# A change to a kernel

A Trainium2 kernel in raw Bass for eight cores. Each change is traced through the code before it is run; then its result is given, and at the end why.

## The inputs

From the reference program:

~~~python
kernel_name = 'mk_xattn_ffn_d2_seqx_r8_77def8'
~~~

The reference program's inputs, by name, type and shape, before any split over the cores:

~~~text
x: float32 [4, 512, 128]
ctx_1024: float32 [4, 32, 128]
mask_BxS2_bk0: bool [4, 32]
L0_xattn_qkv_w: float32 [384, 128]
L0_xattn_qkv_b: float32 [384]
L0_xattn_sa_out_w: float32 [128, 128]
L0_xattn_sa_out_b: float32 [128]
L0_xattn_in_proj_w: float32 [384, 128]
L0_xattn_in_proj_b: float32 [384]
L0_xattn_mha_out_w: float32 [128, 128]
L0_xattn_mha_out_b: float32 [128]
L0_xattn_lin1_w: float32 [512, 128]
L0_xattn_lin1_b: float32 [512]
L0_xattn_lin2_w: float32 [128, 512]
L0_xattn_lin2_b: float32 [128]
L0_xattn_ln1_g: float32 [128]
L0_xattn_ln1_b: float32 [128]
L0_xattn_ln2_g: float32 [128]
L0_xattn_ln2_b: float32 [128]
L0_xattn_ln3_g: float32 [128]
L0_xattn_ln3_b: float32 [128]
L0_ffn_gate_w: float32 [128, 8]
L0_ffn_gate_b: float32 [8]
L0_ffn_w1: float32 [8, 128, 128]
L0_ffn_b1: float32 [8, 128]
L0_ffn_w2: float32 [8, 128, 128]
L0_ffn_b2: float32 [8, 128]
L1_xattn_ln_x_w: float32 [128]
L1_xattn_ln_x_b: float32 [128]
L1_xattn_ln_l_w: float32 [128]
L1_xattn_ln_l_b: float32 [128]
L1_xattn_Wq: float32 [128, 512]
L1_xattn_Wkv: float32 [128, 1024]
L1_xattn_q_scale: float32 [64]
L1_xattn_k_scale: float32 [64]
L1_xattn_Wo: float32 [512, 128]
L1_xattn_ln_o_w: float32 [128]
L1_xattn_ln_o_b: float32 [128]
L1_ffn_gate_weight: float32 [32, 128]
L1_ffn_e_score_correction_bias: float32 [32]
L1_ffn_experts_gate_up: float32 [32, 128, 128]
L1_ffn_experts_down: float32 [32, 128, 64]
L1_ffn_shared_gate_w: float32 [128, 128]
L1_ffn_shared_up_w: float32 [128, 128]
L1_ffn_shared_down_w: float32 [128, 128]
~~~

## The kernel

This version passes the check below. Parts that the changes do not touch are left out, as marked.

~~~python
from contextlib import ExitStack
import concourse.bass as bass
from concourse import mybir
F32, F16, U8 = mybir.dt.float32, mybir.dt.float16, mybir.dt.uint8
ALU = mybir.AluOpType
ACT = mybir.ActivationFunctionType
AX = mybir.AxisListType
P = 128
CORES, B, S, M = 8, 4, 512, 32
HALVES = CORES // B
SH = S // HALVES
NT = SH // P
KT = S // P
H0, D0 = 8, 16
FF = 512
FC = FF // P
# ... lines 17 to 20 left out
HG = P // M
# ... lines 22 to 29 left out
EPS = 1e-5
# ... lines 31 to 35 left out
WS = 2.0 ** 10
AS = 2.0 ** 6
DS = 1.0 / (WS * AS)
QS = 2.0 ** 8
KS = 2.0 ** 5
PARTS = 2
# ... lines 42 to 60 stand in the diff
ITEMS = [("ctx", 0, 0)] + [("own", h, kp) for kp in range(KT // 2) for h in range(H1)]
FIRST_ITEMS = 1 + H1
LAG = 2
OF_GROUP = [[n for n, i in enumerate(ITEMS) if i[0] == "own" and i[1] // HG == g] for g in range(GROUPS)]
GROUP_START, GROUP_END = [z[0] for z in OF_GROUP], [z[-1] for z in OF_GROUP]
DV = D1 + 1
SLOTS = 3
SIM_BANK = [n % 2 if n < FIRST_ITEMS else n % 3 for n in range(len(ITEMS))]
def last_user(slots, n):
# ... lines 70 to 99 stand in the diff
    late.down/2 late.gate_up/11 late.weigh/4 late.down/3 late.gate_up/12 late.weigh/5 late.down/4 late.gate_up/13
    late.weigh/6 late.down/5 late.gate_up/14 late.weigh/7 late.down/6 late.gate_up/15 late.weigh/8 late.down/7
    late.gate_up/16 late.weigh/9 late.down/8 late.weigh/10 late.down/9 late.weigh/11 late.down/10 late.weigh/12
    late.down/11 late.weigh/13 late.down/12 late.weigh/14 late.weigh/15 late.turned late.down/13 late.ffn_back
"""
def steps(text):
    out = []
    for word in text.split():
        stream, step = word.split(".")
        name, *k = step.split("/")
        k = tuple(int(z) for z in k)
        of = {"own": OWN, "other": OTHER, "late": LATE, "set": SETUP}[stream]
# ... lines 112 to 118 stand in the diff
def offsets(cols):
    at, out = 0, {}
    for name, n in cols:
        out[name] = (at, n)
        at += n
    return out
def named(step):
    return step if isinstance(step, tuple) else (step, 0)
def two_layer_kernel(nc, x, ctx_in, ctxT_in, mask, slabs_in, rows, b2_in, sel0_in, sel1_in, out):
    with ExitStack() as stack:
        def sb(name, shape, dt=F32):
            return stack.enter_context(nc.sbuf_tensor("s_" + name, shape, dt))
        def sem(name):
            return stack.enter_context(nc.semaphore(name))
        def per_half(name):
            return [sem(f"{name}_{s}") for s in ("own", "other")]
        def per_stream(name):
            return [sem(f"{name}_{s}") for s in ("own", "other", "late")]
# ... lines 137 to 140 left out
        nrm = sb("nrm", [P, 3, SH])
        feat = sb("feat", [P, 3, SH])
        stat = sb("stat", [P, 3, NT, 6])
        mv = sb("mv", [P, 3, NT, 2])
        ve, rstd = sb("ve", [P, 3, NT]), sb("rstd", [P, 3, NT])
# ... lines 146 to 183 left out
        slab = [gbuf[:, PIECE:] if s is SLAB_G else sb("slab%d" % k, [P, width(s)])[:, :] for k, s in enumerate(SLABS)]
        RW = sb("RW", [P, width(ROWS)])
        where = {name: slab[k][:, at:at + n] for k, s in enumerate(SLABS) for name, (at, n) in offsets(s).items()}
        row = {name: RW[:, at:at + n] for name, (at, n) in offsets(ROWS).items()}
        def W(name, k=None, n=P):
            return where[name] if k is None else where[name][:, k * n:(k + 1) * n]
        def piece16(piece, part):
            _, _, _, cols = PIECES[piece]
            at = 2 * PIECE * piece + part * cols
            return gbuf[:, :].bitcast(F16)[:, at:at + cols]
# ... lines 194 to 198 left out
        ident = W("ident")
        id16 = sb("id16", [P, P], F16)
        b2 = sb("b2", [PARTS * E0, P])
        b2p, b2_low = sb("b2p", [P, P], F16), sb("b2_low", [PARTS * E0, P], F16)
        sel0 = sb("sel0", [P, E0 * P], F16)
# ... lines 204 to 221 stand in the diff
        kc16 = arow[:, 0, :].bitcast(F16).rearrange("p (h d) -> p h d", h=H1)
        kc = sb("kc", [P, H1, P], F16)
        q16 = sb("q16", [P, NT, H1, 2 * D1], F16)
        fu_homes = [slab[IN_E][:, :], hT[:, :, :, :].rearrange("p h j s -> p (h j s)"),
# ... lines 226 to 232 left out
        shift, mb = sb("shift", [P, 1]), sb("mb", [P, 1])
        PS = stack.enter_context(nc.psum_tensor("PS", [P, 8, 512], F32))
        TR, RS, SA, SB_ = 0, 1, 2, 3
        def bank(hf, which):
# ... lines 237 to 243 stand in the diff
        OUT_TURN, LAST_TURN = bank(1, SB_), [bank(1, SB_), bank(1, SA)]
        WO_PS = [bank(0, RS), bank(0, TR)]
        GATE_PS, UP_PS = [bank(0, SA), bank(0, SB_)], [bank(0, RS), bank(1, TR)]
        WEIGHT_PS, FFN_T, FFN_PS = [bank(1, SA), bank(1, SB_)], bank(0, TR), [bank(1, RS), bank(1, TR)]
        def both(src, k):
            return src[:, (k % 2) * SH:(k % 2 + 1) * SH]
        def one(src):
            return src[:, 0:SH]
        def out_turn(g, t, q):
            return LAST_TURN[t][:, q * P:(q + 1) * P] if g == GROUPS - 1 else both(OUT_TURN, q)[:, t * P:(t + 1) * P]
        x_loaded = per_half("x_loaded")
# ... lines 255 to 262 stand in the diff
            "qkv0_psum", "qk0_ready", "vp_ready", "id_ready", "b2_ready", "shift_ready"))
        ctx1_psum, kc_copied, ssc_ready, rnc_ready, kc16_ready, kc_ready, vc_ready, vc_ones, vt_ones = (
            sem(n) for n in ("ctx1_psum", "kc_copied", "ssc_ready", "rnc_ready", "kc16_ready", "kc_ready",
                             "vc_ready", "vc_ones", "vt_ones"))
# ... lines 267 to 273 stand in the diff
        split_ready = sem("split_ready")
        xb_ready, prod_psum = per_half("xb_ready"), per_stream("prod_psum")
        attn0_psum, attn0_dve, attn0_act = (per_half(n) for n in (
            "attn0_psum", "attn0_dve", "attn0_act"))
        SCORES, TURNED = 1, 2
        CENTRED, PROBS_READY = 1, 2
        EXPED, PT0_READY, PT1_READY = 1, 2, 3
        GATE, WEIGHTS = 1, 2
        lin1_psum, hid_act, hid_dve = per_half("lin1_psum"), per_half("hid_act"), per_half("hid_dve")
        gate_psum = per_stream("gate_psum")
        comb_ready, combT_ready = sem("comb_ready"), sem("combT_ready")
        h_psum, relu_ready, down_done, gate_read, summed = (per_half(n) for n in (
            "h_psum", "relu_ready", "down_done", "gate_read", "summed"))
        k_psum, sqk_ready, ssk_ready, rnk_ready, k_scaled, k_high, k_low, kT_psum, kA_ready, v_psum, v_ready = (
            per_half(n) for n in ("k_psum", "sqk_ready", "ssk_ready", "rnk_ready", "k_scaled", "k_high", "k_low",
                                  "kT_psum", "kA_ready", "v_psum", "v_ready"))
        q_psum, sqq_ready, ssq_ready, rnq_ready, q_used, q_high, q_low, qT_psum, qT_ready, qB_ready = (
            sem(n) for n in (
            "q_psum", "sqq_ready", "ssq_ready", "rnq_ready", "q_used", "q_high", "q_low", "qT_psum", "qT_ready",
                             "qB_ready"))
        sim_psum, exp_done, pv_done, group_psum, arow_ready, aT_psum, aT_ready, sig_ready = (sem(n) for n in (
            "sim_psum", "exp_done", "pv_done", "group_psum", "arow_ready", "aT_psum", "aT_ready", "sig_ready"))
        lno_ready, b2_split, idle_ready = (sem(n) for n in ("lno_ready", "b2_split", "idle_ready"))
        g_psum, u_psum, w1_psum, silu_ready, u_copied, early_gated, u_gated, act_ready, ffn_psum, y_ready = (
            sem(n) for n in ("g_psum", "u_psum", "w1_psum", "silu_ready", "u_copied", "early_gated", "u_gated",
# ... lines 299 to 305 stand in the diff
        def up_free(p):
            return (u_copied, p + 1) if p < EARLY else (u_gated, p - EARLY + 1)
        block = stack.enter_context(nc.Block())
        def tile(t):
            return slice(t * P, (t + 1) * P)
        @block.sync
        def _(sp):
# ... lines 313 to 318 stand in the diff
            for k in (IN_K, IN_F, IN_E):
                sp.dma_start(slab[k], slabs_in[k]).then_inc(slab_in[k], 16)
            sp.wait_ge(zeroed, 2)
            sp.dma_start(sel0[0:PARTS * E0, :], sel0_in).then_inc(small_in, 16)
            sp.dma_start(b2[:, :], b2_in).then_inc(small_in, 16)
            sp.dma_start(maskb[:, :], mask).then_inc(small_in, 16)
            sp.dma_start(slab[IN_G], slabs_in[IN_G]).then_inc(slab_in[IN_G], 16)
            sp.dma_start(sel1[0:PARTS * E1, :], sel1_in).then_inc(small_in, 16)
            sp.dma_start(slab[IN_D], slabs_in[IN_D]).then_inc(slab_in[IN_D], 16)
            sp.wait_ge(b2_split, 1)
            sp.dma_start(b2p[E0:PARTS * E0, :], b2_low[E0:PARTS * E0, :]).then_inc(b2_ready, 16)
            for t in range(NT):
                sp.wait_ge(y_ready, t + 1)
                sp.dma_start(out.rearrange("(p t) f -> p t f", p=P)[:, t, :], Y[:, tile(t)]).then_inc(stored, 16)
            sp.wait_ge(stored, NT * 16)
        SMALL_IN = 64
# ... lines 335 to 344 stand in the diff
                    last = nc.tensor.transpose(to[:, h, :], src[:, h, :], id16[:, :])
                return last
            def mm3(dst, stat_parts, mov_parts):
                mm(dst, stat_parts[0], mov_parts[0], start=True, stop=False)
                mm(dst, stat_parts[0], mov_parts[1], start=False, stop=False)
# ... lines 350 to 368 stand in the diff
                    mm(bank(1, SA)[:, 0:M], W("wkT"), ctxT[:, :], start=True, stop=True)
                    mm(bank(1, SA)[:, M:2 * M], W("wvT"), ctxT[:, :], start=True, stop=True).then_inc(kv0_psum, 1)
                elif name == "ctx_turn":
                    pe.wait_ge(slab_in[IN_I], 16)
                    pe.wait_ge(ctx_nrm_ready, 1)
# ... lines 374 to 435 stand in the diff
                    if h == OTHER:
                        pe.wait_ge(vc_ready, 1)
                    for g in range(2):
# ... lines 439 to 442 left out
                elif name == "ca":
                    pe.wait_ge(vp_ready, 1)
                    rows_product([feat[:, h, :]] + [both(pT[:, h, :], g) for g in range(2)],
# ... lines 446 to 465 stand in the diff
                elif name == "gate0":
                    pe.wait_ge(feat_ready[h], 4)
                    for t in range(NT):
# ... lines 469 to 471 left out
                elif name == "hidden":
                    if k == 0:
                        pe.wait_ge(slab_in[IN_E], 16)
                    if k >= 2:
                        pe.wait_ge(relu_ready[h], k - 1)
                    mm(one(bank(h, EXPERT[k % 2])), W("w1", k), feat[:, h, :], start=True, stop=True).then_inc(h_psum[h], 1)
                elif name == "out":
# ... lines 479 to 485 left out
                    dst = bank(h, EXPERT_OUT[k % 2])
# ... lines 487 to 494 left out
                elif name in ("k_rows", "v_rows", "q_rows"):
                    nm, done = {"k_rows": ("Wk", k_psum[h]), "v_rows": ("Wv", v_psum[h]), "q_rows": ("Wq", q_psum)}[name]
                    pe.wait_ge(feat_ready[h], 5)
                    for t in range(NT):
                        if name == "v_rows":
                            pe.wait_ge(k_scaled[h], t + 1)
                        dst = bank(h, (RS, TR)[t] if name == "q_rows" else (SA, SB_)[t])
# ... lines 502 to 549 left out
            def late(step):
                name, k = named(step)
                if name == "attn":
# ... lines 553 to 565 left out
                    if k < len(ITEMS):
# ... lines 567 to 570 left out
                        for j in range(2):
                            dst = both(SIM[SIM_BANK[k]], j)
# ... lines 573 to 601 left out
                elif name == "comb1_turn":
                    pe.wait_ge(comb_ready, 1)
                    dst = bank(0, TR).bitcast(F16)
# ... lines 605 to 647 left out
        def _(act):
            def copy(dst, src, scale=1.0):
                return nc.scalar.activation(dst, src, ACT.Copy, scale=scale)
            def affine(dst, src, scale, bias):
                return nc.scalar.activation(dst, src, ACT.Identity, bias=bias, scale=scale)
            def set_up(name, piece=None):
                if name == "ctx_turn":
                    act.wait_ge(slab_in[IN_A], 16)
                    act.wait_ge(ctxT_psum, 1)
                    src = bank(0, SB_)[:, 0:M].unsqueeze(1).broadcast_to([P, HG, M])
                    affine(ctx_nT[:, :, :], src, W("lnx_w"), W("lnx_b")).then_inc(ctx_feat, 1)
# ... lines 659 to 665 stand in the diff
                    copy(kcf, bank(1, SA)).then_inc(kc_copied, 1)
# ... lines 667 to 678 stand in the diff
                    act.wait_ge(nrmT_psum[h], 1)
                    copy(feat[:, h, :], bank(h, TR)[:, 0:SH]).then_inc(feat_ready[h], 1)
                elif name in ("n1_turn", "n2_turn"):
                    n = 2 if name == "n1_turn" else 3
# ... lines 683 to 689 stand in the diff
                elif name == "probs_turn":
                    act.wait_ge(attn0_psum[h], TURNED)
                    for g in range(2):
                        copy(both(pT[:, h, :], g), one(bank(h, PROBS[g]))).then_inc(attn0_act[h], 1)
                elif name == "lin1":
                    for j in range(0, FC, 2):
                        act.wait_ge(lin1_psum[h], j + 1)
                        nc.scalar.activation(hT[:, h, j, :], one(bank(h, HIDDEN[j])), ACT.Relu,
                                             bias=W("lin1_b")[:, j:j + 1]).then_inc(hid_act[h], 1)
                elif name == "y_turn":
                    act.wait_ge(nrmT_psum[h], 4)
                    copy(feat[:, h, :], bank(h, TR)[:, 0:SH]).then_inc(feat_ready[h], 1)
                elif name == "hidden":
# ... lines 703 to 705 left out
                    nc.scalar.activation(er[:, h, k % 2, :], one(bank(h, EXPERT[k % 2])), ACT.Relu,
                                         bias=W("b1")[:, k:k + 1]).then_inc(relu_ready[h], 1)
# ... lines 708 to 724 left out
                elif name == "v_rows":
                    for t in range(NT):
                        act.wait_ge(v_psum[h], t + 1)
                        src = bank(h, (SA, SB_)[t]).rearrange("p (h d) -> p h d", d=D1)
# ... lines 729 to 747 left out
            def late(step):
                name, k = named(step)
                if name == "attn":
                    if k < len(ITEMS):
# ... lines 752 to 757 left out
                        else:
# ... lines 759 to 763 left out
                            for j in range(2):
                                hf, t = divmod(2 * kp + j, NT)
                                last = nc.scalar.activation(both(pr[:, k % SLOTS, :], j), both(SIM[SIM_BANK[k]], j), ACT.Exp,
                                                            bias=shift[:, :], scale=rnk[:, hf, t, hd:hd + 1])
# ... lines 768 to 773 left out
                elif name == "z_turn":
                    act.wait_ge(nrmT_psum[LATE], 1)
                    copy(feat[:, LATE, :], bank(1, TR)[:, 0:SH]).then_inc(feat_ready[LATE], 1)
                    copy(xh[:, :], bank(1, TR)[:, 0:SH], AS).then_inc(feat_ready[LATE], 1)
# ... lines 778 to 781 left out
                elif name == "comb1_turn":
                    act.wait_ge(gate_psum[LATE], WEIGHTS)
                    copy(comb1T[0:PARTS * E1, :], bank(0, TR).bitcast(F16)[0:PARTS * E1, 0:SH]).then_inc(combT_ready, 1)
                elif name == "gate_up":
# ... lines 786 to 789 left out
                    if k < EARLY:
                        act.wait_ge(u_psum, k + 1)
                        copy(fu_copy[:, k % 2, :], one(UP_PS[k % 2]), DS).then_inc(u_copied, 1)
                elif name == "turned":
# ... lines 794 to 801 stand in the diff
                elif stream == LATE:
                    late(step)
                else:
                    half(stream, step)
        @block.gpsimd
        def _(pool):
            g = nc.gpsimd
            steps = [0]
            def then(ins):
                steps[0] += 1
                ins.then_inc(pool_step, 1)
                pool.wait_ge(pool_step, steps[0])
# ... lines 814 to 817 left out
            def set_up(name, piece=None):
                if name == "ctx_stats":
                    pool.wait_ge(ctx_stats, 1)
                    g.tensor_tensor(crstd[:, :], cve[:, :], mhalf[0:M, 0:1], ALU.pow).then_inc(ctx_rstd, 1)
                    pool.wait_ge(ctx_rstd, 1)
                elif name == "context_kv":
                    pool.wait_ge(rows_in, 16)
                    g.tensor_tensor(qks[:, :], row["q_scale"], row["k_scale"], ALU.mult).then_inc(qks_ready, 1)
                elif name == "value_out":
                    g.tensor_copy(vc[:, :, D1:DV], W("own_group").unsqueeze(2)).then_inc(vc_ones, 1)
                elif name == "ctx_unit":
# ... lines 829 to 831 left out
                    g.tensor_tensor(rnc[:, :], nnc[:, :], W("own_group"), ALU.mult).then_inc(rnc_ready, 1)
                elif name == "ctx_scaled":
# ... lines 834 to 838 left out
                    g.tensor_tensor(k3, k3, qks[:, :].unsqueeze(1).broadcast_to([P, H1, D1]), ALU.mult)\
                        .then_inc(kcf_ready, 1)
                elif name == "b2_parts":
# ... lines 842 to 851 stand in the diff
            def rsqrt_var(s, n):
                pool.wait_ge(stats_ready[s], n)
                g.tensor_tensor(rstd[:, s, :], ve[:, s, :], mhalf[:, 0:NT], ALU.pow).then_inc(rstd_ready[s], 1)
            def half(h, step):
# ... lines 856 to 859 left out
                if name == "n1_norm":
                    pool.wait_ge(rows_in, 16)
# ... lines 862 to 864 left out
                elif name == "k_norm":
                    for t in range(NT):
                        pool.wait_ge(ssk_ready[h], t + 1)
                        then(g.tensor_tensor(nnk[:, h, t, :], ssk[:, h, t, :], mhalf[:, :], ALU.pow))
                        g.tensor_scalar(rnk[:, h, t, :], nnk[:, h, t, :], 1.0 / L2_EPS, SIM_SCALE / (QS * KS),
                                        ALU.min, ALU.mult).then_inc(rnk_ready[h], 1)
# ... lines 871 to 876 left out
            def late(step):
# ... lines 878 to 885 left out
                    rsqrt_var(LATE, 2)
                elif name == "gate_up" and k < EARLY:
                    pool.wait_ge(u_copied, k + 1)
# ... lines 889 to 896 stand in the diff
            g.memset(b2p[:, :], 0.0)
            g.memset(comb1T[:, :], 0.0)
            g.memset(sel1[:, :], 0.0).then_inc(zeroed, 1)
# ... lines 900 to 911 left out
        def _(dve):
# ... lines 913 to 915 left out
            def then(ins):
                steps[0] += 1
                ins.then_inc(dve_step, 1)
                dve.wait_ge(dve_step, steps[0])
# ... lines 920 to 923 left out
            def swap_halves(dst, src):
                v.tensor_copy(dst[0:D1], src[D1:P])
                return v.tensor_copy(dst[D1:P], src[0:D1])
# ... lines 927 to 935 stand in the diff
                    v.tensor_copy(id16[:, :], ident).then_inc(id_ready, 1)
                elif name == "ctx_stats":
                    dve.wait_ge(ctx_in_sb, 32)
                    then(v.bn_stats(cstat[:, :], ctx_rows[:, :]))
                    then(v.bn_aggr(cmv[:, :], cstat[:, :]))
                    v.tensor_scalar(cve[:, :], cmv[:, 1:2], EPS, None, ALU.add).then_inc(ctx_stats, 1)
                elif name == "fold_w":
# ... lines 943 to 982 stand in the diff
                elif name == "ctx_unit":
                    dve.wait_ge(kc_copied, 1)
                    v.tensor_reduce(ssc[:, :], heads(sqc), AX.X, ALU.add).then_inc(ssc_ready, 1)
                elif name == "ctx_halves":
# ... lines 987 to 996 stand in the diff
                elif name == "shift":
                    dve.wait_ge(small_in, SMALL_IN)
                    dve.wait_ge(qks_ready, 1)
# ... lines 1000 to 1003 left out
                    v.tensor_scalar(mb[:, :], mb[:, :], shift[:, :], None, ALU.add).then_inc(shift_ready, 1)
# ... lines 1005 to 1009 left out
            def spread(s, twice=False):
                for t in range(NT):
                    last = v.bn_aggr(mv[:, s, t, :], stat[:, s, t, :])
                then(last)
                gain, add = (1.0 + EPS, EPS * EPS) if twice else (1.0, EPS)
                v.tensor_scalar(ve[:, s, :], mv[:, s, :, 1], gain, add, ALU.mult, ALU.add).then_inc(stats_ready[s], 1)
# ... lines 1016 to 1024 stand in the diff
                                                  ALU.subtract, ALU.mult)
                then(last)
            def add_normalised(s, n, to):
# ... lines 1028 to 1032 left out
            def product_stats(h, n):
                dve.wait_ge(prod_psum[h], n)
# ... lines 1035 to 1043 left out
            def half(h, step):
# ... lines 1045 to 1047 left out
                    stats(h, X0[:, h, :])
                elif name == "x_norm":
                    normalise(h, 1, X0[:, h, :])
                elif name == "fold":
# ... lines 1052 to 1058 stand in the diff
                    v.tensor_tensor(sc[:, h, :].rearrange("p (g m) -> p g m", m=M), s3,
                                    hmax[:, h, :].unsqueeze(2).broadcast_to([P, NT * H0, M]), ALU.subtract)\
                        .then_inc(attn0_dve[h], 1)
                elif name == "probs":
                    dve.wait_ge(attn0_act[h], EXPED)
# ... lines 1064 to 1072 left out
                elif name == "lin1":
                    for j in range(1, FC, 2):
                        dve.wait_ge(lin1_psum[h], j + 1)
                        v.tensor_scalar(hT[:, h, j, :], one(bank(h, HIDDEN[j])), W("lin1_b")[:, j:j + 1], 0.0,
                                        ALU.add, ALU.max).then_inc(hid_dve[h], 1)
# ... lines 1078 to 1142 left out
            def late(step):
# ... lines 1144 to 1222 left out
def kernel(**inputs):
# ... lines 1224 to 1255 left out
    for nm, m in (("gateT", gu[:, :I1]), ("upT", gu[:, I1:])):
# ... lines 1257 to 1266 left out
    shared = {
        **{"slab%d" % k: np.concatenate([part[n] for n, _ in s], axis=1) for k, s in enumerate(SLABS)},
        "rows": np.concatenate([a[across[n]] for n, _ in ROWS])[None], "b2": np.tile(a["L0_ffn_b2"], (PARTS, 1)),
# ... lines 1270 to 1272 left out
    for c in range(CORES):
        b, own = divmod(c, HALVES)
# ... lines 1275 to 1286 left out
~~~

## The check

Each version is built for the chip and then run in the instruction-level simulator with its race detector on. The run must end, and the outputs must be finite and agree with the reference within bounds. A version can fail by a data race, a semaphore race, a deadlock, NaN or inf, wrong values, a read of memory that it has not written, or a refusal by the build. The simulator fills memory that was never written with NaN and refuses most reads of bytes that still belong to an earlier tile.

## Change 1, to the kernel above

~~~diff
--- before.py
+++ after.py
@@ -42,19 +42,20 @@
 QUAD = 32
 OWN, OTHER, LATE, SETUP = 0, 1, 2, 3
 SLAB_I = [("ident", P)]
+SLAB_B = [("sa_bv", 1), ("sa_wv", P), ("sa_oT", P)]
 SLAB_A = [("head_of_row", H0), ("own_group", H1),
-          ("sa_bv", 1), ("ln1_g", 1), ("ln1_b", 1), ("bq", 1), ("bk", 1), ("bv", 1),
+          ("ln1_g", 1), ("ln1_b", 1), ("bq", 1), ("bk", 1), ("bv", 1),
           ("ln2_g", 1), ("ln2_b", 1), ("lnl_w", 1), ("lnl_b", 1), ("lin1_b", FC), ("b1", E0),
           ("lnx_w", 1), ("lnx_b", 1),
-          ("sa_wv", P), ("sa_oT", P), ("wq", P), ("wkT", P), ("wvT", P), ("mha_oT", P)]
+          ("wq", P), ("wkT", P), ("wvT", P), ("mha_oT", P)]
 SLAB_F = [("lin1T", FF), ("lin2T", FC * P), ("gate_w", E0)]
 SLAB_E = [("w1", E0 * P), ("w2", E0 * P)]
 SLAB_K = [("Wk", INNER), ("Wv", INNER), ("Wq", INNER)]
 PIECE = 512
 SLAB_G = [(nm + str(k), PIECE) for k in range(EP * P // PIECE) for nm in ("gateT", "upT")] + [("shared", 2 * P)]
 SLAB_D = [("Wo", PAIRS * P), ("route_wT", E1), ("downT", EP * P), ("sh_downT", P)]
-SLABS = [SLAB_I, SLAB_A, SLAB_K, SLAB_F, SLAB_E, SLAB_G, SLAB_D]
-IN_I, IN_A, IN_K, IN_F, IN_E, IN_G, IN_D = range(len(SLABS))
+SLABS = [SLAB_I, SLAB_B, SLAB_A, SLAB_K, SLAB_F, SLAB_E, SLAB_G, SLAB_D]
+IN_I, IN_B, IN_A, IN_K, IN_F, IN_E, IN_G, IN_D = range(len(SLABS))
 ROWS = [("sa_b", P), ("mha_b", P), ("lin2_b", P), ("ln3_g", P), ("ln3_b", P), ("lno_w", P), ("lno_b", P),
         ("gate_b", E0), ("route_b", E1), ("q_scale", D1), ("k_scale", D1)]
 PIECES = [(nm, IN_G, 0, n) for nm, n in SLAB_G]
@@ -70,30 +71,29 @@
     return max((m for m in range(n) if slots[m] == slots[n]), default=None)
 EARLY = 8
 BY_WEIGHT = 13
-SPINS = [12, 4, 3, 4, 3, 6, 5, 2, 16]
+SPINS = [8, 3, 2, 2, 2, 6, 2, 16]
 AHEAD = 4
 ROUTE_STEPS = 4
 ORDER_TEXT = """
-    set.spin/0 own.x_stats other.x_stats set.fold_w own.x_norm other.x_norm set.fold_bias set.spin/1 own.x_turn set.context_kv other.x_turn
-    set.ctx_stats own.fold other.fold own.n1_norm set.query_keys set.spin/2 set.ctx_norm set.bias_halves set.consts own.n1_turn
-    set.ctx_turn set.value_out own.scores other.n1_norm set.ctx_rows1 set.ctx_unit own.probs other.n1_turn
-    set.spin/3 other.scores set.spin/4 other.probs own.probs_turn set.ctx_scaled own.ca own.n2_norm set.ctx_halves
-    other.probs_turn other.ca own.n2_turn own.lin1 other.n2_norm own.lin2 set.ctx_turn1
-    own.n3_norm other.n2_turn set.b2_parts own.y_norm set.spin/5 other.lin1 set.spin/6 set.shift own.y_turn
-    set.spin/7
-    own.gate0 own.hidden/0 own.hidden/1 other.lin2 own.out/0 own.hidden/2 own.out/1 own.hidden/3 set.split/0 other.n3_norm
-    own.out/2 own.hidden/4 own.out/3 other.y_norm own.hidden/5 set.split/1 own.out/4 other.y_turn own.hidden/6
-    own.out/5 other.gate0 own.hidden/7 set.split/2 own.out/6 other.hidden/0 own.out/7 other.hidden/1 own.moe_back
-    other.out/0 other.hidden/2 other.out/1 other.hidden/3 set.split/3 own.lat_norm other.out/2 own.lat_turn
-    other.hidden/4 other.out/3 own.q_rows other.hidden/5 set.split/4 own.k_rows other.out/4 own.k_high/0 other.hidden/6
+    set.spin/0 own.x_stats set.fold_w set.fold_bias set.spin/1 own.x_norm set.ctx_stats other.x_stats own.x_turn own.fold
+    set.context_kv set.spin/2 own.n1_norm set.query_keys other.x_norm own.n1_turn other.x_turn set.context_v set.ctx_norm
+    own.scores own.centre set.ctx_turn own.exp other.fold set.value_out set.ctx_rows1 own.probs other.n1_norm set.value_add
+    set.spin/3 own.probs_turn other.n1_turn set.ctx_vc own.ca other.scores set.ctx_unit own.n2_norm other.centre own.n2_turn
+    set.spin/4 own.lin1 other.exp set.ctx_scaled other.probs set.ctx_halves own.lin2 other.probs_turn own.n3_norm other.ca
+    set.ctx_turn1 set.spin/5 own.y_norm other.n2_norm set.b2_parts set.shift own.y_turn set.spin/6
+    own.gate0 own.hidden/0 other.n2_turn own.hidden/1 own.out/0 own.hidden/2 other.lin1 own.out/1 own.hidden/3
+    own.out/2 other.lin2 own.hidden/4 own.out/3 other.n3_norm own.hidden/5 own.out/4 other.y_norm own.hidden/6
+    own.out/5 other.y_turn own.hidden/7 own.out/6 other.gate0 other.hidden/0 own.out/7 other.hidden/1 own.moe_back
+    other.out/0 other.hidden/2 other.out/1 other.hidden/3 own.lat_norm other.out/2 own.lat_turn
+    other.hidden/4 other.out/3 own.q_rows other.hidden/5 own.k_rows other.out/4 own.k_high/0 other.hidden/6
     own.k_low/0 own.k_high/1 own.q_unit/0 other.out/5 own.q_unit/1 own.k_low/1 other.hidden/7 own.k_turn/0
     own.k_turn/1 own.q_low/0 own.q_low/1 own.k_norm other.out/6 own.q_turn/0 own.q_turn/1 own.v_rows
-    other.out/7 other.moe_back late.attn/0 other.lat_norm late.attn/1 other.lat_turn late.attn/2 late.attn/3
+    other.out/7 other.moe_back late.attn/0 other.lat_norm late.attn/1 other.lat_turn late.attn/2 set.split/0 late.attn/3
     other.k_rows other.k_high/0 other.k_low/0 other.k_high/1 late.attn/4 late.attn/5 other.k_norm other.k_low/1
-    other.v_rows late.attn/6 set.split/5 other.k_turn/0 other.k_turn/1 late.attn/7 late.attn/8 late.attn/9
-    set.split/6 late.attn/10 late.attn/11 late.attn/12 set.split/7 late.attn/13 late.attn/14 set.split/8
-    late.attn/15 late.attn/16 late.attn/17
-    late.wo_first late.attn/18 late.wo set.spin/8 late.no_norm late.z_norm late.z_turn
+    other.v_rows late.attn/6 set.split/1 other.k_turn/0 other.k_turn/1 late.attn/7 set.split/2 late.attn/8 late.attn/9
+    set.split/3 late.attn/10 late.attn/11 set.split/4 late.attn/12 set.split/5 late.attn/13 set.split/6 late.attn/14
+    set.split/7 late.attn/15 set.split/8 late.attn/16 late.attn/17
+    late.wo_first late.attn/18 late.wo set.spin/7 late.no_norm late.z_norm late.z_turn
     late.route late.pick/0 late.gate_up/0 late.pick/1 late.gate_up/1 late.gate_up/2 late.gate_up/3 late.pick/2
     late.pick/3 late.gate_up/4 late.gate_up/5 late.gate_up/6 late.comb1_turn late.gate_up/7 late.weigh/0
     late.gate_up/8 late.weigh/1 late.down/0 late.gate_up/9 late.weigh/2 late.down/1 late.gate_up/10 late.weigh/3
@@ -112,7 +112,6 @@
         out.append((of, (name, *k) if k or of == SETUP else name))
     return out
 ORDER = steps(ORDER_TEXT)
-BY_VECTOR = 5
 SPLIT_ORDER = [step[1] for stream, step in ORDER if stream == SETUP and step[0] == "split"]
 def width(cols):
     return sum(n for _, n in cols)
@@ -204,18 +203,14 @@
         sel1 = sb("sel1", [P, EP * P], F16)
         maskb = sb("maskb", [P, 1], U8)
         mhalf = sb("mhalf", [P, H1])
-        ones = sb("ones", [P, P], F16)
-        bias_rows = sb("bias_rows", [P, 2 * P + H0 * M], F16)
-        FOLD_B, LIN2_B, QUERY_B = bias_rows[:, 0:P], bias_rows[:, P:2 * P], bias_rows[:, 2 * P:]
+        one_row, sa_row, fold_b = sb("one_row", [1, P]), sb("sa_row", [1, P]), sb("fold_b", [P, P])
         foldT = sb("foldT", [P, P])
-        fold_row = sb("fold_row", [1, P])
         ctx_rows, ctxT = sb("ctx_rows", [M, P]), sb("ctxT", [P, M])
         cstat, cmv, cve, crstd = (sb(n, [M, w]) for n, w in (("cstat", 6), ("cmv", 2), ("cve", 1), ("crstd", 1)))
         ctx_nrm, ctx_nT = sb("ctx_nrm", [M, P]), sb("ctx_nT", [P, HG, M])
         kT0, vT0 = sb("kT0", [P, M]), sb("vT0", [P, M])
         Kb, Vb = sb("Kb", [P, H0 * M]), sb("Vb", [P, H0 * M])
         QK = sb("QK", [P, H0 * M])
-        qb_row = sb("qb_row", [1, H0 * M])
         Vp = sb("Vp", [P, 2, P])
         ssc, nnc, rnc = sb("ssc", [P, H1]), sb("nnc", [P, H1]), sb("rnc", [P, H1])
         sqc, kcf = (aT[:, k * PAIRS // 2:(k + 1) * PAIRS // 2, :].rearrange("p a s -> p (a s)") for k in range(2))
@@ -237,7 +232,7 @@
             return PS[:, 4 * hf + which, :]
         TURNED_K = [(RS, TR), (SA, SB_)]
         PROBS = [SB_, SA]
-        HIDDEN = [SA, SB_, TR, RS]
+        HIDDEN = [RS, SB_, SA, TR]
         EXPERT, EXPERT_OUT = [SA, TR], [RS, SB_]
         SIM = [bank(0, SA), bank(0, SB_), bank(1, SA)]
         PV = [[bank(g, RS), bank(g, TR)] for g in range(GROUPS)]
@@ -255,8 +250,8 @@
         ctx_in_sb, small_in, rows_in = sem("ctx_in_sb"), sem("small_in"), sem("rows_in")
         slab_in = [sem("slab_in%d" % k) for k in range(len(SLABS))]
         stored = sem("stored")
-        fold_psum, foldT_ready, fold_row_ready = (sem(n) for n in (
-            "fold_psum", "foldT_ready", "fold_row_ready"))
+        fold_psum, foldT_ready, fold_b_ready, sa_row_in = (sem(n) for n in (
+            "fold_psum", "foldT_ready", "fold_b_ready", "sa_row_in"))
         ctx_stats, ctx_rstd, ctx_nrm_ready, ctxT_psum, ctx_feat, kv0_psum, kvb_ready = (sem(n) for n in (
             "ctx_stats", "ctx_rstd", "ctx_nrm_ready", "ctxT_psum", "ctx_feat", "kv0_psum", "kvb_ready"))
         qkv_psum, qk_ready, vp_ready, id_ready, b2_ready, shift_ready = (sem(n) for n in (
@@ -267,7 +262,7 @@
         FOLD_W, FOLD_ROW = 1, 2
         KEYS0, VALUES0 = 1, 2
         KEYS1, VALUES1, KEYS1_TURNED = 1, 2, 3
-        high_done, high_dve, low_done_g = (sem(n) for n in ("high_done", "high_dve", "low_done_g"))
+        high_dve, low_done_g = (sem(n) for n in ("high_dve", "low_done_g"))
         dve_step, pool_step = sem("dve_step"), sem("pool_step")
         stats_ready, rstd_ready, nrm_ready, nrmT_psum, feat_ready = (per_stream(n) for n in (
             "stats_ready", "rstd_ready", "nrm_ready", "nrmT_psum", "feat_ready"))
@@ -299,7 +294,7 @@
                              "act_ready", "ffn_psum", "y_ready"))
         yT_ready, ffn_rows = sem("yT_ready"), sem("ffn_rows")
         pv_first = sem("pv_first")
-        qb_ready, lin2_b_ready, zeroed = sem("qb_ready"), sem("lin2_b_ready"), sem("zeroed")
+        zeroed = sem("zeroed")
         qks_ready, kcf_ready, kc_high = sem("qks_ready"), sem("kcf_ready"), sem("kc_high")
         def gated_plane(p):
             return (early_gated, p + 1) if p < EARLY else (u_gated, p - EARLY + 1)
@@ -313,6 +308,7 @@
             def rows_of(dram):
                 return dram.rearrange("(p t) f -> p (t f)", p=P)
             sp.dma_start(X0[:, OWN, :], rows_of(x[OWN])).then_inc(x_loaded[OWN], 16)
+            sp.dma_start(slab[IN_B], slabs_in[IN_B]).then_inc(slab_in[IN_B], 16)
             sp.dma_start(slab[IN_A], slabs_in[IN_A]).then_inc(slab_in[IN_A], 16)
             sp.dma_start(X0[:, OTHER, :], rows_of(x[OTHER])).then_inc(x_loaded[OTHER], 16)
             sp.dma_start(RW[:, :], rows[0, :].partition_broadcast(P)).then_inc(rows_in, 16)
@@ -335,10 +331,6 @@
         @block.tensor
         def _(pe):
             mm = nc.tensor.matmul
-            def turn(dst, src):
-                for t in range(NT):
-                    last = nc.tensor.transpose(dst[:, tile(t)], src[:, tile(t)], ident)
-                return last
             def turn16(dst, src):
                 to = dst.bitcast(F16).rearrange("p (h k) -> p h k", k=P)
                 for h in range(H1):
@@ -350,19 +342,19 @@
                 return mm(dst, stat_parts[1], mov_parts[0], start=False, stop=True)
             def set_up(name, k=0):
                 if name == "spin":
-                    to = {5: bank(0, SA), 6: bank(0, SA), 7: bank(0, SA), 8: bank(1, RS)}.get(k, bank(0, SB_))
+                    to = {3: bank(0, TR), 5: bank(0, SA), 6: bank(0, SA), 7: bank(1, RS)}.get(k, bank(0, SB_))
                     if k == 0:
                         pe.wait_ge(idle_ready, 1)
-                    if k == 3:
-                        pe.wait_ge(ctx_feat, 1)
                     for _ in range(SPINS[k]):
                         mm(to, idle_src[:, 0:P], idle_src[:, :], start=True, stop=True)
                 elif name == "fold_w":
-                    pe.wait_ge(slab_in[IN_A], 16)
+                    pe.wait_ge(slab_in[IN_B], 16)
                     mm(bank(1, RS)[:, 0:P], W("sa_wv"), W("sa_oT"), start=True, stop=True).then_inc(fold_psum, 1)
                 elif name == "fold_bias":
-                    pe.wait_ge(slab_in[IN_A], 16)
-                    mm(bank(1, SB_)[0:1, 0:P], W("sa_bv"), W("sa_oT"), start=True, stop=True).then_inc(fold_psum, 1)
+                    pe.wait_ge(sa_row_in, 16)
+                    pe.wait_ge(zeroed, 1)
+                    mm(bank(1, SB_)[:, 0:P], W("sa_bv").broadcast_to([P, P]), W("sa_oT"), start=True, stop=False)
+                    mm(bank(1, SB_)[:, 0:P], one_row[:, :], sa_row[:, :], start=False, stop=True).then_inc(fold_psum, 1)
                 elif name == "context_kv":
                     pe.wait_ge(slab_in[IN_A], 16)
                     pe.wait_ge(ctx_in_sb, 32)
@@ -374,62 +366,61 @@
                     nc.tensor.transpose(bank(0, SB_)[:, 0:M], ctx_nrm[:, :], ident[0:M, 0:M]).then_inc(ctxT_psum, 1)
                 elif name == "query_keys":
                     pe.wait_ge(kvb_ready, KEYS0)
-                    mm(bank(0, SA)[:, 0:H0 * M], W("wq"), Kb[:, :], start=True, stop=True)
-                    mm(bank(1, SA)[0:1, 0:H0 * M], W("bq"), Kb[:, :], start=True, stop=True).then_inc(qkv_psum, 1)
+                    mm(bank(0, SA)[:, 0:H0 * M], W("wq"), Kb[:, :], start=True, stop=True).then_inc(qkv_psum, 1)
                 elif name == "value_out":
                     pe.wait_ge(kvb_ready, VALUES0)
-                    pe.wait_ge(fold_row_ready, 1)
                     for g in range(2):
-                        last = mm(bank(1, SB_)[:, tile(g)], Vb[:, tile(g)], W("mha_oT"), start=True, stop=True)
+                        last = mm(bank(0, RS)[:, tile(g)], Vb[:, tile(g)], W("mha_oT"), start=True, stop=True)
                     last.then_inc(qkv_psum, 1)
                 elif name == "ctx_rows1":
                     pe.wait_ge(slab_in[IN_K], 16)
                     pe.wait_ge(ctx_feat, 1)
                     src = ctx_nT[:, :, :].rearrange("p j m -> p (j m)")
-                    pe.wait_ge(qk_ready, 2)
                     mm(bank(1, SA), src, W("Wk"), start=True, stop=True).then_inc(ctx1_psum, 1)
-                    pe.wait_ge(vp_ready, 1)
                     mm(bank(1, SB_), src, W("Wv"), start=True, stop=True).then_inc(ctx1_psum, 1)
                 elif name == "ctx_turn1":
                     pe.wait_ge(id_ready, 1)
                     pe.wait_ge(kc16_ready, 1)
-                    pe.wait_ge(attn0_act[OTHER], PT1_READY)
-                    turn16(bank(1, SA), kc16).then_inc(ctx1_psum, 1)
+                    pe.wait_ge(feat_ready[OTHER], 2)
+                    turn16(bank(1, TR), kc16).then_inc(ctx1_psum, 1)
             def half(h, step):
                 name, k = named(step)
                 def to_feat(n):
-                    pe.wait_ge(nrm_ready[h], n)
-                    turn(bank(h, TR), nrm[:, h, :]).then_inc(nrmT_psum[h], 1)
+                    for t in range(NT):
+                        pe.wait_ge(nrm_ready[h], NT * (n - 1) + t + 1)
+                        last = nc.tensor.transpose(bank(h, TR)[:, tile(t)], nrm[:, h, tile(t)], ident)
+                    last.then_inc(nrmT_psum[h], 1)
                 def rows_product(src, weights, ready, bias=None):
+                    if bias is not None:
+                        mm(bank(h, RS)[:, 0:SH].rearrange("p (t c) -> p t c", t=NT), ident,
+                           bias.unsqueeze(1).broadcast_to([P, NT, P]), start=True, stop=False)
                     for t in range(NT):
                         for j, (s, w) in enumerate(zip(src, weights)):
                             if t == 0:
                                 for r, value in ready.get(j, []):
                                     pe.wait_ge(r, value)
-                            last = mm(bank(h, RS)[:, tile(t)], s[:, tile(t)], w, start=(j == 0),
-                                      stop=(bias is None and j == len(src) - 1))
-                        if bias is not None:
-                            last = mm(bank(h, RS)[:, tile(t)], ones[:, :], bias, start=False, stop=True)
+                            last = mm(bank(h, RS)[:, tile(t)], s[:, tile(t)], w, start=(bias is None and j == 0),
+                                      stop=(j == len(src) - 1 and (bias is None or t == NT - 1)))
                     return last
                 if name == "x_turn":
                     pe.wait_ge(slab_in[IN_I], 16)
                     to_feat(1)
                 elif name == "fold":
-                    pe.wait_ge(fold_row_ready, 1)
-                    rows_product([feat[:, h, :]], [foldT[:, :]], {0: [(feat_ready[h], 1), (foldT_ready, 1)]},
-                                 FOLD_B).then_inc(prod_psum[h], 1)
+                    pe.wait_ge(fold_b_ready, 1)
+                    pe.wait_ge(foldT_ready, 1)
+                    rows_product([feat[:, h, :]], [foldT[:, :]], {0: [(feat_ready[h], 1)]}, fold_b[:, :]).then_inc(prod_psum[h], 1)
                 elif name == "n1_turn":
                     to_feat(2)
                 elif name == "scores":
-                    pe.wait_ge(feat_ready[h], 2)
                     pe.wait_ge(qk_ready, 1)
-                    pe.wait_ge(qb_ready, 1)
                     if h == OTHER:
                         pe.wait_ge(kc_copied, 2)
-                    for t in range(NT):
-                        dst = bank(h, SA)[:, t * H0 * M:(t + 1) * H0 * M]
-                        mm(dst, feat[:, h, tile(t)], QK[:, :], start=True, stop=False)
-                        last = mm(dst, ones[:, :], QUERY_B, start=False, stop=True)
+                    mm(bank(h, SA).rearrange("p (t c) -> p t c", t=NT), W("bq").broadcast_to([P, P]),
+                       Kb[:, :].unsqueeze(1).broadcast_to([P, NT, H0 * M]), start=True, stop=False)
+                    pe.wait_ge(feat_ready[h], 2)
+                    for t in range(NT):
+                        last = mm(bank(h, SA)[:, t * H0 * M:(t + 1) * H0 * M], feat[:, h, tile(t)], QK[:, :], start=False,
+                                  stop=(t == NT - 1))
                     last.then_inc(attn0_psum[h], 1)
                 elif name == "probs_turn":
                     pe.wait_ge(attn0_dve[h], PROBS_READY)
@@ -446,20 +437,21 @@
                                  [ident] + [Vp[:, g, :] for g in range(2)],
                                  {1: [(attn0_act[h], PT0_READY)], 2: [(attn0_act[h], PT1_READY)]}).then_inc(prod_psum[h], 1)
                 elif name == "n2_turn":
+                    if h == OTHER:
+                        pe.wait_ge(kc_ready, 1)
                     to_feat(3)
                 elif name == "lin1":
                     pe.wait_ge(feat_ready[h], 3)
                     pe.wait_ge(slab_in[IN_F], 16)
-                    if h == OTHER:
-                        pe.wait_ge(kc_ready, 1)
                     for j in range(FC):
                         mm(one(bank(h, HIDDEN[j])), W("lin1T", j), feat[:, h, :], start=True, stop=True)\
                             .then_inc(lin1_psum[h], 1)
                 elif name == "lin2":
-                    pe.wait_ge(lin2_b_ready, 1)
+                    pe.wait_ge(rows_in, 16)
+                    pe.wait_ge(hid_act[h], 1)
                     rows_product([feat[:, h, :]] + [hT[:, h, j, :] for j in range(FC)],
                                  [ident] + [W("lin2T", j) for j in range(FC)],
-                                 {0: [(hid_dve[h], FC // 2)], 1: [(hid_act[h], FC // 2)]}, LIN2_B)\
+                                 {0: [(hid_dve[h], FC // 2)], 1: [(hid_act[h], FC // 2)]}, row["lin2_b"])\
                         .then_inc(prod_psum[h], 1)
                 elif name == "y_turn":
                     to_feat(4)
@@ -659,7 +651,12 @@
                 elif name == "query_keys":
                     act.wait_ge(qkv_psum, KEYS0)
                     copy(QK[:, :], bank(0, SA)[:, 0:H0 * M]).then_inc(qk_ready, 1)
-                    copy(qb_row[:, :], bank(1, SA)[0:1, 0:H0 * M]).then_inc(qk_ready, 1)
+                elif name == "fold_bias":
+                    act.wait_ge(fold_psum, FOLD_ROW)
+                    copy(fold_b[:, :], bank(1, SB_)[:, 0:P]).then_inc(fold_b_ready, 1)
+                elif name == "ctx_turn1":
+                    act.wait_ge(ctx1_psum, KEYS1_TURNED)
+                    copy(kc[:, :, :].rearrange("p h k -> p (h k)"), bank(1, TR).bitcast(F16)).then_inc(kc_ready, 1)
                 elif name == "ctx_rows1":
                     act.wait_ge(ctx1_psum, KEYS1)
                     nc.scalar.activation(sqc, bank(1, SA), ACT.Square).then_inc(kc_copied, 1)
@@ -667,12 +664,6 @@
                 elif name == "ctx_scaled":
                     act.wait_ge(kcf_ready, 1)
                     copy(kc16[:, :, 0:D1], kcf.rearrange("p (h d) -> p h d", d=D1)).then_inc(kc_high, 1)
-                elif name == "split" and piece < BY_VECTOR:
-                    nm, s, c0, cols = PIECES[piece]
-                    act.wait_ge(slab_in[s], 16)
-                    if piece > 0:
-                        act.wait_ge(low_done_g, piece)
-                    copy(piece16(piece, 0), W(nm)[:, c0:c0 + cols], WS).then_inc(high_done, 1)
             def half(h, step):
                 name, k = named(step)
                 if name == "x_turn":
@@ -683,7 +674,7 @@
                     act.wait_ge(nrmT_psum[h], n)
                     affine(feat[:, h, :], bank(h, TR)[:, 0:SH], W("ln%d_g" % (n - 1)), W("ln%d_b" % (n - 1)))\
                         .then_inc(feat_ready[h], 1)
-                elif name == "scores":
+                elif name == "exp":
                     act.wait_ge(attn0_dve[h], CENTRED)
                     nc.scalar.activation(sc[:, h, :], sc[:, h, :], ACT.Exp, scale=float(D0) ** -0.5)\
                         .then_inc(attn0_act[h], 1)
@@ -794,8 +785,9 @@
                     act.wait_ge(ffn_psum, BY_WEIGHT)
                     copy(yT, one(FFN_T)).then_inc(yT_ready, 1)
             act.dma_start(slab[IN_I], slabs_in[IN_I]).then_inc(slab_in[IN_I], 16)
+            act.dma_start(sa_row[:, :], rows[:, offsets(ROWS)["sa_b"][0]:offsets(ROWS)["sa_b"][0] + P]).then_inc(sa_row_in, 16)
+            act.dma_start(ctxT[:, :], ctxT_in).then_inc(ctx_in_sb, 16)
             act.dma_start(ctx_rows[:, :], ctx_in).then_inc(ctx_in_sb, 16)
-            act.dma_start(ctxT[:, :], ctxT_in).then_inc(ctx_in_sb, 16)
             for stream, step in ORDER:
                 if stream == SETUP:
                     set_up(*step)
@@ -842,10 +834,7 @@
                     g.memset(vt[:, :, :, D1:DV].rearrange("p t h d -> p (t h) d"), 1.0).then_inc(vt_ones, 1)
                 elif name == "split":
                     nm, _, _, _ = PIECES[piece]
-                    if piece < BY_VECTOR:
-                        pool.wait_ge(high_done, 1 + SPLIT_ORDER.index(piece))
-                    else:
-                        pool.wait_ge(high_dve, 1 + piece - BY_VECTOR)
+                    pool.wait_ge(high_dve, 1 + piece)
                     then(g.tensor_scalar(W(nm), W(nm), WS, 1.0, ALU.mult, ALU.mult))
                     g.tensor_tensor(piece16(piece, 1), W(nm), piece16(piece, 0), ALU.subtract)\
                         .then_inc(low_done_g, 1)
@@ -889,8 +878,7 @@
                     pool.wait_ge(silu_ready, k + 1)
                     g.tensor_tensor(fu(k), fg[:, k % 2, :], fu_copy[:, k % 2, :], ALU.mult)\
                         .then_inc(early_gated, 1)
-            g.memset(ones[:, :], 1.0)
-            g.memset(bias_rows[:, :], 0.0).then_inc(zeroed, 1)
+            g.memset(one_row[:, :], 1.0).then_inc(zeroed, 1)
             pool.wait_ge(zeroed, 1)
             then(g.memset(mhalf[:, :], -0.5))
             g.memset(sel0[:, :], 0.0)
@@ -927,9 +915,6 @@
             def two_parts(parts, value):
                 then(v.tensor_copy(parts[0], value))
                 return v.tensor_tensor(parts[1], value, parts[0], ALU.subtract)
-            def row_halves(dst, src):
-                then(v.tensor_copy(dst[0:1, :], src))
-                return v.tensor_tensor(dst[QUAD:QUAD + 1, :], src, dst[0:1, :], ALU.subtract)
             def set_up(name, piece=None):
                 if name == "consts":
                     dve.wait_ge(slab_in[IN_I], 16)
@@ -943,40 +928,27 @@
                     dve.wait_ge(slab_in[IN_I], 16)
                     dve.wait_ge(fold_psum, FOLD_W)
                     v.tensor_tensor(foldT[:, :], bank(1, RS)[:, 0:P], ident, ALU.add).then_inc(foldT_ready, 1)
-                elif name == "fold_bias":
-                    dve.wait_ge(fold_psum, FOLD_ROW)
-                    dve.wait_ge(rows_in, 16)
-                    dve.wait_ge(zeroed, 1)
-                    then(v.tensor_tensor(fold_row[:, :], bank(1, SB_)[0:1, 0:P], row["sa_b"][0:1, :], ALU.add))
-                    row_halves(FOLD_B, fold_row[:, :]).then_inc(fold_row_ready, 1)
-                elif name == "context_kv":
+                elif name in ("context_kv", "context_v"):
+                    first, bias, src, dst = (0, "bk", kT0, Kb) if name == "context_kv" else (M, "bv", vT0, Vb)
                     dve.wait_ge(kv0_psum, 1)
-                    v.tensor_scalar(kT0[:, :], bank(1, SA)[:, 0:M], W("bk"), None, ALU.add)
-                    then(v.tensor_scalar(vT0[:, :], bank(1, SA)[:, M:2 * M], W("bv"), None, ALU.add))
-                    own_head = W("head_of_row").unsqueeze(2).broadcast_to([P, H0, M])
-                    for src, dst in ((kT0, Kb), (vT0, Vb)):
-                        v.tensor_tensor(dst[:, :].rearrange("p (h m) -> p h m", m=M),
-                                        src[:, :].unsqueeze(1).broadcast_to([P, H0, M]), own_head, ALU.mult)\
-                            .then_inc(kvb_ready, 1)
+                    then(v.tensor_scalar(src[:, :], bank(1, SA)[:, first:first + M], W(bias), None, ALU.add))
+                    v.tensor_tensor(dst[:, :].rearrange("p (h m) -> p h m", m=M),
+                                    src[:, :].unsqueeze(1).broadcast_to([P, H0, M]),
+                                    W("head_of_row").unsqueeze(2).broadcast_to([P, H0, M]), ALU.mult).then_inc(kvb_ready, 1)
                 elif name == "ctx_norm":
                     dve.wait_ge(ctx_rstd, 1)
                     v.tensor_scalar(ctx_nrm[:, :], ctx_rows[:, :], cmv[:, 0:1], crstd[:, 0:1],
                                     ALU.subtract, ALU.mult).then_inc(ctx_nrm_ready, 1)
-                elif name == "bias_halves":
-                    dve.wait_ge(qk_ready, 2)
-                    row_halves(QUERY_B, qb_row[:, :]).then_inc(qb_ready, 1)
-                    dve.wait_ge(rows_in, 16)
-                    row_halves(LIN2_B, row["lin2_b"][0:1, :]).then_inc(lin2_b_ready, 1)
-                elif name == "value_out":
+                elif name == "value_add":
                     dve.wait_ge(qkv_psum, VALUES0)
                     dve.wait_ge(rows_in, 16)
                     v.scalar_tensor_tensor(Vp[:, :, :], row["mha_b"].unsqueeze(1).broadcast_to([P, 2, P]), 1.0 / H0,
-                                           bank(1, SB_)[:, 0:2 * P].rearrange("p (g c) -> p g c", c=P), ALU.mult, ALU.add)\
+                                           bank(0, RS)[:, 0:2 * P].rearrange("p (g c) -> p g c", c=P), ALU.mult, ALU.add)\
                         .then_inc(vp_ready, 1)
                 elif name == "b2_parts":
                     dve.wait_ge(small_in, SMALL_IN)
                     two_parts([b2p[0:PARTS * E0, :], b2_low[:, :]], b2[:, :]).then_inc(b2_split, 1)
-                elif name == "ctx_rows1":
+                elif name == "ctx_vc":
                     dve.wait_ge(ctx1_psum, VALUES1)
                     v.tensor_tensor(vc[:, :, 0:D1], heads(bank(1, SB_)), W("own_group").unsqueeze(2).broadcast_to(
                         [P, H1, D1]), ALU.mult).then_inc(vc_ready, 1)
@@ -987,10 +959,7 @@
                     dve.wait_ge(kc_high, 1)
                     v.tensor_tensor(kc16[:, :, D1:2 * D1], heads(kcf), kc16[:, :, 0:D1], ALU.subtract)\
                         .then_inc(kc16_ready, 1)
-                elif name == "ctx_turn1":
-                    dve.wait_ge(ctx1_psum, KEYS1_TURNED)
-                    v.tensor_copy(kc[:, :, :].rearrange("p h k -> p (h k)"), bank(1, SA).bitcast(F16)).then_inc(kc_ready, 1)
-                elif name == "split" and piece >= BY_VECTOR:
+                elif name == "split":
                     dve.wait_ge(slab_in[IN_G], 16)
                     dve.wait_ge(low_done_g, piece)
                     v.tensor_scalar(piece16(piece, 0), W(PIECES[piece][0]), WS, None, ALU.mult).then_inc(high_dve, 1)
@@ -1016,9 +985,8 @@
             def normalise(s, n, src):
                 dve.wait_ge(rstd_ready[s], n)
                 for t in range(NT):
-                    last = v.tensor_scalar(nrm[:, s, tile(t)], src[:, tile(t)], mv[:, s, t, 0:1], rstd[:, s, t:t + 1],
-                                           ALU.subtract, ALU.mult)
-                last.then_inc(nrm_ready[s], 1)
+                    v.tensor_scalar(nrm[:, s, tile(t)], src[:, tile(t)], mv[:, s, t, 0:1], rstd[:, s, t:t + 1],
+                                    ALU.subtract, ALU.mult).then_inc(nrm_ready[s], 1)
             def centre_gain(s, src, gain):
                 for t in range(NT):
                     last = v.scalar_tensor_tensor(nrm[:, s, tile(t)], src[:, tile(t)], mv[:, s, t, 0:1], gain,
@@ -1052,7 +1020,7 @@
                     product_stats(h, 1)
                 elif name == "n1_norm":
                     normalise(h, 2, bank(h, RS))
-                elif name == "scores":
+                elif name == "centre":
                     dve.wait_ge(attn0_psum[h], SCORES)
                     s3 = bank(h, SA).rearrange("p (g m) -> p g m", m=M)
                     then(v.tensor_reduce(hmax[:, h, :], s3, AX.X, ALU.max))
~~~

### Trace

1. Hunks in order.
- SLAB_B is new (sa_bv, sa_wv, sa_oT) and there are eight slabs.
- SPINS has eight entries; ORDER_TEXT is rewritten; BY_VECTOR goes.
- ones, bias_rows, fold_row and qb_row go; one_row, sa_row, fold_b come.
- HIDDEN is permuted. Semaphores high_done, qb_ready, lin2_b_ready and fold_row_ready go; fold_b_ready and sa_row_in come.
- PE: `turn` is removed, biases start the accumulation, and fold_bias, value_out, ctx_turn1, scores, lin1 and lin2 change banks or waits.
- ACT: fold_bias, ctx_turn1 and exp arms; the split arm goes. Its DMAs gain sa_row and swap the ctx pair.
- Pool: split waits only on high_dve; memset of one_row.
- DVE: context_v, value_add, ctx_vc, centre; normalise increments nrm_ready per tile.

2. Slabs. SP loads B, A, then K, F, E, G, D; ACT loads I. All eight are issued. `W("sa_wv")` and `W("sa_oT")` lie in B, and `pe.wait_ge(slab_in[IN_B], 16)` stands in fold_w, ahead of fold_bias on the same queue. SPINS indices 0 to 7 all exist, and the order uses spin/0 to spin/7.

3. fold_bias. The stationary sa_bv has step 0 over 128 columns, moving sa_oT; row m of the result is bv.T @ oT for every m. The second matmul has K=1: one_row (memset by Pool, zeroed 1) and sa_row (DMA of columns 0:128 of rows, sa_row_in 16). Both waits precede it. ACT copies at fold_psum 2 into fold_b, fold_b_ready 1, waited by `fold`. The values are right.

4. rows_product with a bias. The first matmul covers bank RS[:, 0:256] with start=True, and the rest use start=False. Does a later start clear the bits? `start=(bias is None and j == 0)` gives False at t=0 and t=1, so every column accumulates. For lin2, `ident` times row["lin2_b"] gives the bias in each row, after rows_in 16. stop has no hardware effect according to the Trainium skill's PSUM page.

5. scores. Bank SA as [P,2,256] is 512 fp32 columns, one bank. It starts with bq against Kb repeated twice, then adds feat times QK for t=0,1. qk_ready 1 closes ACT's earlier read of bank(0,SA); for OTHER, kc_copied 2 closes ACT's reads of bank(1,SA).

6. value_out in bank(0,RS). Its previous contents are own.fold, read by DVE own.n1_norm. DVE runs n1_norm, other.x_norm, context_v, and PE waits kvb_ready 2, which context_v gives. The next writer is own.ca, behind vp_ready 1. Closed. ctx_rows1 writes bank(1,SA) after that same kvb_ready 2, so both halves kT0 and vT0 have been read. Its bank(1,SB_) was read by ACT before fold_b_ready.

7. spin/3 in bank(0,TR): own.scores has waited feat_ready[OWN] 2, so ACT is done there. spin/4 in bank(0,SB_): own.ca waited PT0_READY and PT1_READY. spin/5 and spin/6 in bank(0,SA): lin2 waited hid_act 2, so ACT's j=2 read is done.

8. HIDDEN = [RS, SB_, SA, TR]. lin2 starts by writing RS, which was hidden plane 0. `pe.wait_ge(hid_act[h], 1)` says that ACT read j=0. TR is j=3, read by DVE; y_turn follows lin2's hid_dve 2.

9. nrm_ready. x, n1, n2 and y each give 2. to_feat(4) waits 7 and then 8, which agrees if the unseen y_norm uses normalise. The late stream's transpose and its wait are not printed, nor whether it called `turn`. No guess is made.

10. Slab A on Pool. value_out on Pool reads `W("own_group")` with no wait. Formerly own.n1_norm's stats_ready 2 came through PE's fold_w, which waited for slab A. Now fold_w waits for B. The chain to stats_ready[OWN] 2 is PE fold_w, fold_bias, x_turn, fold and DVE up to own.fold; context_kv, the first PE wait for A, comes after own.fold. Pool has rows_in 16, a later DMA from the same SP queue. The DMA page's strongly ordered increment makes that cover slab A on hardware when all 16 engines carry both, but a detector may want an explicit edge. Lines 862 to 864 and 900 to 911 are unseen. This is a possible race.

11. ctx_turn1 writes bank(1,TR). ACT's n1 read there is closed by feat_ready[OTHER] 2, and other.n2_turn waits kc_ready. Its other waits are id_ready 1 and kc16_ready 1. kc16_ready: DVE ctx_halves after ACT ctx_scaled (kc_high), after Pool (kcf_ready), after ctx_unit. The order has ctx_unit, ctx_scaled, ctx_halves, ctx_turn1, so it is reachable.

12. Who increments id_ready? Only `v.tensor_copy(id16[:, :], ident).then_inc(id_ready, 1)` under `if name == "consts"`. The old text held `set.ctx_norm set.bias_halves set.consts own.n1_turn`. The new text, word by word over set steps: spin/0, fold_w, fold_bias, spin/1, ctx_stats, context_kv, spin/2, query_keys, context_v, ctx_norm, ctx_turn, value_out, ctx_rows1, value_add, spin/3, ctx_vc, ctx_unit, spin/4, ctx_scaled, ctx_halves, ctx_turn1, spin/5, b2_parts, shift, spin/6, splits 0 to 8, spin/7. No `set.consts`. The arm is still in DVE set_up, but nothing printed calls it.

13. Consequence. PE reaches set.ctx_turn1 after other.ca and meets `pe.wait_ge(id_ready, 1)` at 0. It never passes. own.y_turn is behind it on PE, so own.gate0, the experts and all attention stop; ACT waits at `act.wait_ge(ctx1_psum, KEYS1_TURNED)`; SP waits for y_ready. A direct DVE call to the arm in unseen lines would save it, but the old order already called it once, so a second call is unlikely.

14. Splits. DVE waits low_done_g = piece for pieces 0 to 8, Pool waits high_dve 1 + piece. The order is ascending, so the pair alternates consistently. They lie after the stop.

15. Weighing. The missing consts step is fixed on every schedule: PE stops at ctx_turn1. The Pool read of own_group comes earlier in time but is only a possible report, given rows_in. The forecast is a hang.

Verdict before the run: it deadlocks (chance of passing: 6 in 100).

### Result

The version deadlocked.

~~~text
DeadlockException: Deadlock detected!
simulate(): machine quiescent with 29 timeline(s) still parked — deadlock:
  core 0 I-1269: parked on SemWait { wait: SyncWait { sync_type: semaphore, id: 145, ant_name: Some("stats_ready_other"), wait_mode: sem_ge_imm, wait_value: Some(4), wait_reg: None }, receive_overhead_ns: 35 }
  core 0 I-1528: parked on SemWait { wait: SyncWait { sync_type: semaphore, id: 177, ant_name: Some("gate_psum_own"), wait_mode: sem_ge_imm, wait_value: Some(1), wait_reg: None }, receive_overhead_ns: 7 }
[cut]
~~~

## Why change 1 failed

Another version passed the same check. Against the failing version:

~~~diff
--- before.py
+++ after.py
@@ -78,7 +78,7 @@
     set.spin/0 own.x_stats set.fold_w set.fold_bias set.spin/1 own.x_norm set.ctx_stats other.x_stats own.x_turn own.fold
     set.context_kv set.spin/2 own.n1_norm set.query_keys other.x_norm own.n1_turn other.x_turn set.context_v set.ctx_norm
     own.scores own.centre set.ctx_turn own.exp other.fold set.value_out set.ctx_rows1 own.probs other.n1_norm set.value_add
-    set.spin/3 own.probs_turn other.n1_turn set.ctx_vc own.ca other.scores set.ctx_unit own.n2_norm other.centre own.n2_turn
+    set.consts set.spin/3 own.probs_turn other.n1_turn set.ctx_vc own.ca other.scores set.ctx_unit own.n2_norm other.centre own.n2_turn
     set.spin/4 own.lin1 other.exp set.ctx_scaled other.probs set.ctx_halves own.lin2 other.probs_turn own.n3_norm other.ca
     set.ctx_turn1 set.spin/5 own.y_norm other.n2_norm set.b2_parts set.shift own.y_turn set.spin/6
     own.gate0 own.hidden/0 other.n2_turn own.hidden/1 own.out/0 own.hidden/2 other.lin1 own.out/1 own.hidden/3
~~~

The new `ORDER_TEXT` drops `set.consts`. The DVE arm under `if name == "consts"` stays in the source, but no word of the order calls it, so `v.tensor_copy(id16[:, :], ident).then_inc(id_ready, 1)` never runs. That is the only printed increment of `id_ready`. After `other.ca`, PE reaches `set.ctx_turn1` and stops at `pe.wait_ge(id_ready, 1)` with the semaphore at 0.

`own.gate0` and `other.lin2` stand behind it on PE. The message fits: I-1528 waits for `gate_psum_own` 1, which needs `own.gate0`. I-1269 waits for `stats_ready_other` 4, most likely Pool's wait in `other.lin2`, which needs the product of that step. Neither printed wait names `id_ready`; the list is cut.

The older order had `set.consts` before `own.n1_turn`, which protected the same wait there. The repair puts it after `set.value_add`. DVE then waits only for `slab_in[IN_I]`, a load nothing blocks, and copies `id16` long before `ctx_turn1`. That is a cure, since the copy also supplies the data that `turn16` reads.

The rule comes from the code: a `wait_ge` for 1 or more on a semaphore at 0 that nothing increments never ends. A chip would hang too; not run.

The trace in hindsight. The forecast was right. Steps 12 and 13 decided it: the set steps were listed in order, `set.consts` was absent, and PE was placed at `pe.wait_ge(id_ready, 1)` ahead of `own.gate0`. The message's `gate_psum_own` 1 agrees. 

Step 9 rested on the left-out `y_norm` and late lines, and step 13 on unseen DVE lines for the absence of a direct call; for the simulator, the passing run settles step 9, and the deadlock together with that one-word repair settles step 13. Step 10's doubt, Pool's unwaited read of `W("own_group")` in `value_out`, is also in the passing version, where the detector reported no race. Which edge orders it is not printed, and no chip run shows it.

To carry over. When a hand-written step order is rewritten, compare the old and new lists of steps word by word, and for each step that vanished while its arm stays, find the waits on the semaphores that arm increments.
